# A change to a kernel

A Trainium2 kernel in raw Bass. Each change is traced through the code before it is run; then its result is given, and at the end why.

## The inputs

The reference program's inputs, by name, type and shape:

~~~text
x: float32 [16, 512, 256]
ctx_768: float32 [16, 1601, 192]
L0_xattn_Wq: float32 [256, 256]
L0_xattn_Wk: float32 [192, 256]
L0_xattn_Wv: float32 [192, 256]
L0_xattn_Wo: float32 [256, 256]
L0_xattn_bo: float32 [256]
L0_ffn_w_gate: float32 [704, 256]
L0_ffn_w_up: float32 [704, 256]
L0_ffn_w_down: float32 [256, 704]
~~~

## The kernel

This version passes the check below. Parts that the changes do not touch are left out, as marked.

~~~python
from contextlib import ExitStack
import concourse.bass as bass
from concourse import mybir
F32 = mybir.dt.float32
BF16 = mybir.dt.bfloat16
I32 = mybir.dt.int32
ALU = mybir.AluOpType
ACT = mybir.ActivationFunctionType
AX_X = mybir.AxisListType.X
P = 128
HEADS, HEAD_DIM = 16, 16
PER_GROUP = 4
PHASES = HEADS // PER_GROUP
D = HEADS * HEAD_DIM
NQ = 512
QT = NQ // P
BLOCK = 16
LN_EPS = 1e-5
SCORE_SCALE = HEAD_DIM ** -0.5
STACK = [(0, 0), (0, 1), (0, 2), (1, 0), (1, 1), (2, 0)]
SROWS = len(STACK) * HEAD_DIM
SHIFT = 3
TINY = 1e-12
BELOW_TIE = 1.0 - 2.0 ** -22
ROUNDER = 1.5 * 2.0 ** 22
EXPONENT_BITS = 0x7F800000
PIECES = 4
PIECE_FROM, PIECE_TO = 4, 22
def events(kind, key_tiles, h_pieces):
    half = 2 * key_tiles
    at = {}
    def put(h, *event):
        at.setdefault(h, []).append(event)
# ... lines 34 to 85 left out
        rounds = {h for h in at for e in at[h] if e[0] in ROUNDS}
        last = 0
        for earliest, event in pre:
# ... lines 89 to 97 left out
ROUNDS = {"heads_T", "out_proj", "xq_T", "gate_up", "h_T", "down", "heads_out", "maxima",
          "x_T", "ctx_T", "q_proj", "k_proj", "v_proj", "w_T", "bias"}
def build(nc, x, ctx_768, Wq, Wk, Wv, Wo, bo, w_gate, w_up, w_down, out):
    B = x.shape[0]
    NK, C = ctx_768.shape[1:]
    F = w_gate.shape[0]
    KEY_TILES = -(-NK // P)
    TAIL = NK - (KEY_TILES - 1) * P
    C1 = C - P
    FT = -(-F // P)
    FTAIL = F - (FT - 1) * P
    STEPS = PHASES * KEY_TILES
    HALF = 2 * KEY_TILES
    KW = NK + NK % 2
    V1 = HEAD_DIM + 1
    assert B % 2 == 0 and B >= 4 and D == 2 * P and KEY_TILES == 13 and FT == 6
    def key_rows(m):
        return P if m < KEY_TILES - 1 else TAIL
    def chunk(c):
        a = c * NQ
        return a, min(NQ, NK - a)
    CHUNKS = -(-NK // NQ)
    piece_at = [NK * c // PIECES for c in range(PIECES + 1)]
    NSCORES = PER_GROUP * KEY_TILES
    NPIECE = PER_GROUP * QT * PIECES
    GW = 256
    gate_w = [min(GW, F - j * GW) for j in range(-(-F // GW))]
    EVENTS = {kind: events(kind, KEY_TILES, len(gate_w)) for kind in ("first", "middle", "last", "tail")}
    PROLOGUE = ([("load_x",), ("load_ctx", 0), ("load_ctx", 1), ("bias",), ("ln1_stats",), ("ln1_apply",),
# ... lines 127 to 131 left out
    EARLY = len(PROLOGUE) - 7
    def order(kind):
        if kind == "start":
            return PROLOGUE + [("maxima", 0)]
        return [e for h in sorted(EVENTS[kind]) for e in EVENTS[kind][h]]
    ROUND = {k: {e: n for n, e in enumerate(e for e in order(k) if e[0] in ROUNDS)}
             for k in ("start", "first", "middle", "last", "tail")}
    R_START, R_FIRST, R_BODY = (len(ROUND[k]) for k in ("start", "first", "middle"))
    RING = 3
    def banks_free(n, per_group):
        if n >= RING:
            return n - RING + 1
        return max(b + 1 for b in range(per_group) if b % RING == n) - per_group
    assert R_START + R_FIRST >= R_BODY
    def transposes(event):
        return event[0] in ("x_T", "ctx_T", "xq_T", "h_T", "w_T", "heads_out", "heads_T", "maxima", "bias")
# ... lines 148 to 162 left out
        def put(cost, *item):
            seq.append(item)
            cycles.append(cost)
        def put_rounds(events):
            for e in events:
                if e[0] in ROUNDS:
                    for i, cost in enumerate(round_parts(e)):
                        put(cost, "round", e, i)
        def spread(group, first, end):
            total = sum(cycles[first:end])
            done, n, new = 0, 0, []
            for item, cost in zip(seq[first:end], cycles[first:end]):
                new.append((item, cost))
                done += cost
                while n < NPIECE and done * NPIECE >= total * (n + 1):
                    new.append((("piece", group, n), 0))
                    n += 1
            seq[first:end] = [item for item, _ in new]
            cycles[first:end] = [cost for _, cost in new]
# ... lines 182 to 216 left out
    SEQUENCE = {k: sequence(k) for k in ("start", "first", "middle", "last", "tail")}
    def count(batch, per, k):
        reg, n = batch
        return n * per + k if reg is None else reg * (2 * per) + (n * per + k)
    def later(batch, n):
        return batch[0], batch[1] + n
    def at_start(batch):
        return batch[0] is None and batch[1] == 0
    def index(batch):
        return count(batch, 1, 0)
    def rounds_before(kind, batch, event):
        n = ROUND[kind][event]
        if kind == "start":
            return n
        if kind == "first":
            return R_START + n
        extra = R_START + R_FIRST - R_BODY
        if kind == "tail":
            n += len(ROUND["last"])
            batch = later(batch, -1)
        return count(batch, R_BODY, extra + n)
    def rounds_until(kind, batch, event):
        n = rounds_before(kind, batch, event)
        return n + 1
    ctx = ExitStack()
    with ctx:
        def sb(name, shape, dt):
            return ctx.enter_context(nc.sbuf_tensor(name, shape, dt))
        def ps(name, shape, dt):
            return ctx.enter_context(nc.psum_tensor(name, shape, dt))
        def sem(name):
            return ctx.enter_context(nc.semaphore(name))
        k_stack = sb("k_stack", [SROWS + SHIFT, 2, PER_GROUP, KW], BF16)
        q_stack = sb("q_stack", [SROWS + SHIFT, 2, PER_GROUP, NQ], BF16)
# ... lines 251 to 253 left out
        probs = sb("probs", [P, 2, PER_GROUP, NQ], F32)
        piece_max = sb("piece_max", [P, PER_GROUP * QT, PIECES], F32)
# ... lines 256 to 258 left out
        neg_rows = sb("neg_rows", [SHIFT * PER_GROUP * QT, P], BF16)
# ... lines 260 to 267 left out
        x_T = sb("x_T", [P, 2, NQ], F32)
        ctx_in = sb("ctx_in", [P, 2, 4, C], F32)
        ctx_T = sb("ctx_T", [P, 2, KW], F32)
# ... lines 271 to 276 left out
        bias = sb("bias", [P, D], F32)
        bias_row = sb("bias_row", [1, D], F32)
        ones_row = sb("ones_row", [1, P], F32)
        resid = sb("resid", [P, QT, D], F32)
        heads_T = sb("heads_T", [P, 2, P], F32)
        x1 = sb("x1", [P, QT, D], F32)
# ... lines 283 to 286 left out
        xq_grid = sb("xq_grid", [P, D], F32)
        xq_small = sb("xq_small", [P, 3, D // BLOCK], F32)
        xq_T = sb("xq_T", [P, 2, P], F32)
        tanh_g = sb("tanh_g", [P, GW], F32)
        silu_g = sb("silu_g", [P, GW], F32)
        h = sb("h", [P, 2, F], F32)
        h_grid = sb("h_grid", [P, F], F32)
        h_small = sb("h_small", [P, 3, F // BLOCK], F32)
        h_T = sb("h_T", [P, FT, P], F32)
# ... lines 296 to 299 left out
        eps = sb("eps", [P, QT], F32)
        pause = sb("pause", [P, 1], F32)
        zeros = sb("zeros", [P, NQ], F32)
        piece_ps = ps("piece_ps", [P, RING, 512], F32)
        score_ps = ps("score_ps", [P, RING, 512], F32)
        out_ps = ps("out_ps", [P, 512], F32)
        work = ps("work", [P, 512], F32)
        work_filled = sem("work_filled")
        work_drained = sem("work_drained")
        scores_ready = sem("scores_ready")
        probs_ready = sem("probs_ready")
        pv_done = sem("pv_done")
        group_taken = sem("group_taken")
        pieces_ready = sem("pieces_ready")
        pieces_max = sem("pieces_max")
# ... lines 315 to 324 left out
        tanh_ready = sem("tanh_ready")
        silu_step = sem("silu_step")
# ... lines 327 to 341 left out
        y_free = [sem(f"y_free{i}") for i in range(2)]
        KSTACKED = 16 * len(STACK)
        block = ctx.enter_context(nc.Block())
        def run(eng, body):
            body("first", (None, 0))
            with eng.Fori(0, (B - 2) // 2) as i:
                body("middle", (i, 1))
                body("middle", (i, 2))
            body("last", (None, B - 1))
            body("tail", (None, B))
        def next_groups_batch(kind, batch, group):
            if kind == "start":
                return later(batch, 1)
            return batch if group else later(batch, 1)
        def at_step(batch, step):
            if step < 0:
                return later(batch, -1), PHASES - 1, KEY_TILES - 1
            return (batch,) + divmod(step, KEY_TILES)
        x_rows = x.rearrange("b (p t) d -> b p t d", t=QT)
        out_rows = out.rearrange("b (p t) d -> b p t d", t=QT)
        def resid_batch(kind, batch):
            return later(batch, -1)
        def w_view(i):
            if i < 6:
                return h[0:(P if i < FT - 1 else FTAIL), i % 2, 0:2 * D]
            return h[:, i % 2, :]
        @block.sync
        def _(sp):
# ... lines 370 to 375 left out
            def load_w(i):
                n = i % 2
                if i >= 2:
                    sp.wait_ge(work_filled, rounds_until("first", (None, 0), ("w_T", i - 2, 1 if i - 2 > 5 else 0)))
                if i < 6:
                    rows = P if i < FT - 1 else FTAIL
                    for u, w in enumerate((w_gate, w_up)):
                        sp.dma_start(h[0:rows, n, u * D:(u + 1) * D], w[i * P:i * P + rows, :]).then_inc(w_loaded[n], 16)
                else:
                    r = i - 6
                    sp.dma_start(h[:, n, :], w_down[r * P:(r + 1) * P, :]).then_inc(w_loaded[n], 16)
            def handle(kind, batch, event):
# ... lines 388 to 410 left out
                elif name == "stack":
# ... lines 412 to 420 left out
                    for j in range(PER_GROUP):
                        rows = slice((first + j) * HEAD_DIM, (first + j + 1) * HEAD_DIM)
                        for n, (qp, kp) in enumerate(STACK):
                            to = slice(n * HEAD_DIM, (n + 1) * HEAD_DIM)
                            sp.dma_start(q_stack[to, par, j, :], q_parts[rows, half, qp, :]).then_inc(q_stacked[par][j], 16)
                            sp.dma_start(k_stack[to, par, j, 0:NK], k_parts[rows, half, kp, 0:NK]).then_inc(k_stacked[par][j], 16)
                elif name == "maxima":
                    g = event[1]
                    sp.wait_ge(work_drained, rounds_until(kind, batch, event))
                    for n in range(SHIFT):
                        r = PER_GROUP * QT
                        if n == 1 and g % 2 and (g == 1 or kind != "last"):
# ... lines 433 to 436 left out
                    load_w(event[1] + 2)
                elif name == "down":
                    t = event[1]
                    sp.wait_ge(work_drained, rounds_until(kind, batch, event))
                    sp.dma_start(out_rows[index(resid_batch(kind, batch)), :, t, :], y[:, t % 2, :]).then_inc(y_free[t % 2], 16)
            def parts_split(of, half):
                sp.wait_ge(split_step, count(of, 4 * (CHUNKS + 1), 2 * (CHUNKS + 1) * (half + 1)))
            def body_before_done(kind, batch, start_event):
                if kind == "first":
                    sp.wait_ge(work_filled, rounds_until("start", None, start_event))
                elif kind != "start":
                    sp.wait_ge(scores_ready, count(batch, NSCORES * PHASES, 0))
# ... lines 449 to 452 left out
            def body(kind, batch):
                for _, es in sorted(EVENTS[kind].items()):
                    for e in es:
                        handle(kind, batch, e)
            run(sp, body)
            for n in range(2):
                sp.wait_ge(y_free[n], 16 * (B * QT // 2 + 1))
        @block.tensor
        def _(pe):
            def open_round(kind, batch, event):
                n = rounds_before(kind, batch, event)
                if not (isinstance(n, int) and n == 0):
                    pe.wait_ge(work_drained, n)
            def fill(kind, batch, event, part):
                nxt = (None, 0) if kind == "start" else later(batch, 1)
                old = later(batch, -1)
                name = event[0]
                if part == 0:
                    open_round(kind, batch, event)
                if name == "bias":
                    pe.wait_ge(proj_loaded, 7 * 16)
# ... lines 474 to 553 left out
            def scores(batch, g, m, j):
                par, r, n = g % 2, key_rows(m), PER_GROUP * m + j
                if n == 0:
                    if g == 0 and at_start(batch):
                        pe.wait_ge(cleared, 3)
                    pe.wait_ge(shift_loaded[par], count(batch, 96, 48 * (g // 2 + 1)))
                if not at_start(batch) or g or n >= RING:
                    pe.wait_ge(probs_ready, count(batch, NSCORES * PHASES, NSCORES * g + banks_free(n, NSCORES)))
                pe.matmul(score_ps[0:r, n % RING, :], k_stack[:, par, j, m * P:m * P + r],
                          q_stack[:, par, j, :], start=True, stop=True).then_inc(scores_ready, 1)
            def weighted(batch, g, m):
                r, step = key_rows(m), g * KEY_TILES + m
                pe.wait_ge(probs_ready, count(batch, NSCORES * PHASES, PER_GROUP * (step + 1)))
                if m == 0:
                    if g or not at_start(batch):
                        pe.wait_ge(group_taken, count(batch, PHASES, g))
                for j in range(PER_GROUP):
                    last = pe.matmul(out_ps[32 * j:32 * j + V1, :], v_ones[0:r, batch[1] % 2, m, PER_GROUP * g + j, :],
                                     probs[0:r, step % 2, j, :], start=(m == 0), stop=(m == KEY_TILES - 1))
                last.then_inc(pv_done, 1)
            def piece(batch, g, n):
                par = g % 2
                j, t, c = n // (QT * PIECES), n // PIECES % QT, n % PIECES
                if t == 0 and c == 0:
                    pe.wait_ge(k_stacked[par][j], count(batch, 2 * KSTACKED, KSTACKED * (g // 2 + 1)))
                    pe.wait_ge(q_stacked[par][j], count(batch, 2 * KSTACKED, KSTACKED * (g // 2 + 1)))
                if not at_start(batch) or g or n >= RING:
                    pe.wait_ge(pieces_max, count(batch, PHASES * NPIECE, g * NPIECE + banks_free(n, NPIECE)))
                lo, hi = piece_at[c], piece_at[c + 1]
                pe.matmul(piece_ps[:, n % RING, 0:hi - lo], q_stack[0:SROWS, par, j, t * P:(t + 1) * P],
                          k_stack[0:SROWS, par, j, lo:hi], start=True, stop=True).then_inc(pieces_ready, 1)
            def body(kind, batch):
                for what, *item in SEQUENCE[kind]:
                    if what == "round":
                        fill(kind, batch, *item)
                    elif what == "scores":
                        scores(*at_step(batch, item[0]), item[1])
                    elif what == "weighted":
                        weighted(*at_step(batch, item[0]))
                    elif what == "piece":
                        piece(next_groups_batch(kind, batch, item[0]), *item)
# ... lines 595 to 597 left out
        def _(act):
            def handle(kind, batch, event):
                nxt = (None, 0) if kind == "start" else later(batch, 1)
                old = later(batch, -1)
                name = event[0]
                if name not in ROUNDS or name in ("out_proj", "down", "heads_out"):
                    return
                act.wait_ge(work_filled, rounds_until(kind, batch, event))
                if name == "bias":
                    act.copy(bias[:], work[:, 0:D]).then_inc(work_drained, 1)
                elif name == "x_T":
                    act.copy(x_T[:, event[1], :], work[:]).then_inc(work_drained, 1)
                elif name == "ctx_T":
                    c, part = event[1:]
                    a, w = chunk(c)
                    lo = 0 if part == 0 else P - C1
                    act.copy(ctx_T[lo:P, part, a:a + w], work[lo:P, 0:w]).then_inc(work_drained, 1)
                elif name == "q_proj":
                    act.copy(q_parts[:, event[1], 0, :], work[:]).then_inc(part0_ready, 1)
                elif name == "k_proj":
                    e, c = event[1:]
                    a, w = chunk(c)
                    act.copy(k_parts[:, e, 0, a:a + w], work[:, 0:w]).then_inc(part0_ready, 1)
                elif name == "v_proj":
# ... lines 622 to 624 left out
                    if kind == "start" and m == 0:
                        act.wait_ge(const_ready, 9)
                    act.copy(v_ones[0:r, nxt[1] % 2, m:m + n, :, 0:HEAD_DIM],
                             work[0:r, 0:n * D].rearrange("p (m h d) -> p m h d", m=n, h=HEADS)).then_inc(work_drained, 1)
                elif name == "maxima":
                    n = SHIFT * PER_GROUP * QT
                    act.copy(neg_rows[:], work[0:n, 0:P // 2].bitcast(BF16)).then_inc(work_drained, 1)
                elif name == "heads_T":
                    act.copy(heads_T[:], work[:, 0:D].rearrange("p (k t) -> p k t", k=2)).then_inc(work_drained, 1)
                elif name == "xq_T":
                    act.copy(xq_T[:], work[:, 0:D].rearrange("p (k t) -> p k t", k=2)).then_inc(work_drained, 1)
                elif name == "gate_up":
                    w = gate_w[event[2]]
                    act.activation(tanh_g[:, 0:w], work[:, 0:w], ACT.Tanh, scale=0.5).then_inc(tanh_ready, 1)
                elif name in ("h_T", "w_T"):
                    i, part = event[1:]
                    if name == "w_T" and i < 6:
                        rows = P if i < FT - 1 else FTAIL
                        act.copy(wgu_T[:, :, :, i * P:i * P + rows].rearrange("p k u r -> p u k r"),
                                 work[:].rearrange("p (u k r) -> p u k r", u=2, k=2)[:, :, :, 0:rows]).then_inc(work_drained, 1)
                        return
                    to = h_T[:, :, :] if name == "h_T" else wd_T[:, :, (i - 6) * P:(i - 5) * P]
                    if part == 0:
                        act.copy(to[:, 0:4, :], work[:].rearrange("p (c t) -> p c t", c=4)).then_inc(work_drained, 1)
                    else:
                        act.copy(to[:, 4, :], work[:, 0:P])
                        act.copy(to[0:FTAIL, 5, :], work[0:FTAIL, P:2 * P]).then_inc(work_drained, 1)
            def exp(batch, g, m, j):
                r, step = key_rows(m), g * KEY_TILES + m
                act.wait_ge(scores_ready, count(batch, NSCORES * PHASES, PER_GROUP * step + j + 1))
                if j == 0 and (not at_start(batch) or step >= 2):
                    act.wait_ge(pv_done, count(batch, STEPS, step - 1))
                act.activation(probs[0:r, step % 2, j, :], score_ps[0:r, (PER_GROUP * m + j) % RING, :],
                               ACT.Exp, scale=SCORE_SCALE).then_inc(probs_ready, 1)
            def take_group(batch, g):
                act.wait_ge(pv_done, count(batch, STEPS, KEY_TILES * (g + 1)))
                act.copy(group_out[:], out_ps[:]).then_inc(group_taken, 1)
            def body(kind, batch):
                for what, *item in SEQUENCE[kind]:
                    if what == "round" and item[1] == 0:
                        handle(kind, batch, item[0])
                    elif what == "scores":
                        exp(*at_step(batch, item[0]), item[1])
                    elif what == "weighted":
                        of, g, m = at_step(batch, item[0])
                        if m == KEY_TILES - 1:
                            take_group(of, g)
            body("start", (None, -1))
            run(act, body)
        def fp4_blocks(ap):
            return ap.rearrange("p (n k) -> p n k", k=BLOCK)
        def over_block(ap, n):
            return ap.rearrange("p (n o) -> p n o", o=1).broadcast_to([ap.shape[0], n, BLOCK])
        @block.vector
        def _(dve):
            def fp4_max(src, small, done, base):
                amax, scale, inv = (small[:, i, :] for i in range(3))
                dve.tensor_reduce(amax, fp4_blocks(src), AX_X, ALU.max, apply_absolute_value=True).then_inc(done, 1)
                dve.wait_ge(done, base(1))
                dve.tensor_scalar(scale, amax, 1.0 / 6.0, TINY, ALU.mult, ALU.max).then_inc(done, 1)
                dve.wait_ge(done, base(2))
                dve.reciprocal(amax, scale).then_inc(done, 1)
                dve.wait_ge(done, base(3))
                dve.tensor_scalar(inv, amax, BELOW_TIE, None, ALU.mult).then_inc(done, 1)
            def fp4_scale(src, small, done, base):
                dve.wait_ge(done, base(4))
                n = src.shape[1] // BLOCK
                dve.tensor_tensor(fp4_blocks(src), fp4_blocks(src), over_block(small[:, 2, :], n), ALU.mult).then_inc(done, 1)
            def fp4_grid(src, grid, done, base):
                dve.wait_ge(done, base(5))
                dve.tensor_scalar(grid.bitcast(I32), src.bitcast(I32), EXPONENT_BITS, None, ALU.bitwise_and).then_inc(done, 1)
                dve.wait_ge(done, base(6))
                dve.tensor_scalar(grid, grid, 1.0, ROUNDER, ALU.max, ALU.mult).then_inc(done, 1)
            def handle(kind, batch, event):
                nxt = (None, 0) if kind == "start" else later(batch, 1)
                old = later(batch, -1)
                name = event[0]
                filled = (lambda: dve.wait_ge(work_filled, rounds_until(kind, batch, event)))
                if name == "ln1_stats":
                    dve.wait_ge(x_loaded, count(nxt, 16, 16))
                    for t in range(QT):
# ... lines 706 to 718 left out
                elif name in ("q_proj", "k_proj"):
# ... lines 720 to 725 left out
                    if not (kind == "start" and n < 2):
                        dve.wait_ge(split_step, count(nxt, 4 * (CHUNKS + 1), 2 * n - 2))
                    dve.tensor_tensor(rest[:, n % 2, 0:w], work[:, 0:w], parts[:, half, 0, a:a + w],
                                      ALU.subtract).then_inc(work_drained, 1)
                elif name == "max_parts":
                    g = event[1]
                    of = nxt if g == 0 else batch
# ... lines 733 to 743 left out
                elif name == "heads_out":
# ... lines 745 to 751 left out
                    to = heads[:, of[1] % 2, :, g * w:(g + 1) * w].rearrange("p t (j c) -> p t j c", j=PER_GROUP)
                    dve.tensor_tensor(to, v[:, :, :, 0:HEAD_DIM],
                                      inv_sum[:].rearrange("p t (j o) -> p t j o", o=1).broadcast_to([P, QT, PER_GROUP, HEAD_DIM]),
                                      ALU.mult).then_inc(work_drained, 1)
                elif name == "out_proj":
                    t = event[1]
                    filled()
                    dve.wait_ge(resid_ready, count(old, 1, 1))
                    dve.tensor_tensor(x1[:, t, :], work[:, 0:D], resid[:, t, :], ALU.add).then_inc(work_drained, 1)
                    dve.wait_ge(work_drained, rounds_until(kind, batch, event))
                    dve.bn_stats(stats2[:], x1[:, t, :]).then_inc(ln2_step, 1)
                    dve.wait_ge(ln2_step, count(old, 3 * QT, 3 * t + 1))
                    dve.memset(pause[:], 0.0)
                    dve.bn_aggr(mean_var2[:], stats2[:]).then_inc(ln2_step, 1)
# ... lines 766 to 775 left out
                elif name == "gate_up":
                    t, j = event[1:]
                    w, n = gate_w[j], len(gate_w)
                    dve.wait_ge(tanh_ready, count(old, n * QT, n * t + j + 1))
                    dve.scalar_tensor_tensor(out=silu_g[:, 0:w], in0=tanh_g[:, 0:w], scalar=1.0, in1=work[:, 0:w],
                                             op0=ALU.add, op1=ALU.mult).then_inc(silu_step, 1)
                    dve.wait_ge(silu_step, count(old, n * QT, n * t + j + 1))
                    dve.scalar_tensor_tensor(out=h[:, t % 2, j * GW:j * GW + w], in0=silu_g[:, 0:w], scalar=0.5,
                                             in1=work[:, GW:GW + w], op0=ALU.mult, op1=ALU.mult).then_inc(work_drained, 1)
                elif name in ("h_max", "h_scale", "h_grid"):
                    t = event[1]
                    base = (lambda k: count(old, 7 * QT, 7 * t + k))
                    src = h[:, t % 2, :]
                    if name == "h_max":
                        dve.wait_ge(work_drained, rounds_until(kind, batch, ("gate_up", t, len(gate_w) - 1)))
                        fp4_max(src, h_small, h_step, base)
                    elif name == "h_scale":
                        fp4_scale(src, h_small, h_step, base)
# ... lines 794 to 810 left out
                elif name == "down":
                    t = event[1]
                    filled()
                    dve.wait_ge(y_free[t % 2], count(old, 32, 16 * (t // 2 + 1)))
                    dve.tensor_tensor(y[:, t % 2, :], work[:, 0:D], x1[:, t, :], ALU.add).then_inc(work_drained, 1)
            def reduce_piece(batch, g, n):
                c = n % PIECES
                dve.wait_ge(pieces_ready, count(batch, PHASES * NPIECE, g * NPIECE + n + 1))
                dve.tensor_reduce(piece_max[:, n // PIECES, c:c + 1], piece_ps[:, n % RING, 0:piece_at[c + 1] - piece_at[c]],
                                  AX_X, ALU.max).then_inc(pieces_max, 1)
            dve.memset(out_ps[:], 0.0).then_inc(cleared, 1)
            dve.memset(neg_parts[:], 0.0).then_inc(cleared, 1)
            dve.memset(k_stack[SROWS:SROWS + SHIFT, :, :, :], 1.0).then_inc(cleared, 1)
            for n in range(2):
                dve.memset(y[:, n, :], 0.0).then_inc(y_free[n], 16)
            def body(kind, batch):
                drain = None
                for what, *item in SEQUENCE[kind]:
                    if what == "piece":
                        reduce_piece(next_groups_batch(kind, batch, item[0]), *item)
                    if drain and (what == "piece" or  what == "event" and item[0][0] not in ROUNDS
                                  or what == "round" and item[1] == 0):
                        handle(kind, batch, drain)
                        drain = None
                    if what == "event" and item[0][0] not in ROUNDS:
                        handle(kind, batch, item[0])
                    elif what == "round" and item[1] == len(round_parts(item[0])) - 1:
                        drain = item[0]
                if drain:
                    handle(kind, batch, drain)
# ... lines 841 to 843 left out
        def _(pool):
# ... lines 845 to 855 left out
            def fp4_round(src, grid, scale, ready, total, done, base):
                pool.wait_ge(ready, total)
                pool.tensor_tensor(src, src, grid, ALU.add).then_inc(done, 1)
                pool.wait_ge(done, base(1))
                pool.tensor_tensor(src, src, grid, ALU.subtract).then_inc(done, 1)
                pool.wait_ge(done, base(2))
                n = src.shape[1] // BLOCK
                pool.tensor_tensor(fp4_blocks(src), fp4_blocks(src), over_block(scale, n), ALU.mult).then_inc(done, 1)
            def handle(kind, batch, event):
# ... lines 865 to 872 left out
                elif name in ("q_proj", "k_proj"):
                    half = event[1]
                    if name == "q_proj":
                        n, a, w, parts = (CHUNKS + 1) * half, 0, NQ, q_parts
                    else:
                        n, (a, w), parts = (CHUNKS + 1) * half + 1 + event[2], chunk(event[2]), k_parts
                    pool.wait_ge(work_drained, rounds_until(kind, batch, event))
                    pool.tensor_tensor(parts[:, half, 1, a:a + w], rest[:, n % 2, 0:w], zeros[:, 0:w], ALU.add).then_inc(split_step, 1)
                    pool.wait_ge(split_step, count(nxt, 4 * (CHUNKS + 1), 2 * n + 1))
                    pool.tensor_tensor(parts[:, half, 2, a:a + w], rest[:, n % 2, 0:w], parts[:, half, 1, a:a + w],
                                       ALU.subtract).then_inc(split_step, 1)
                elif name == "load_resid":
                    pool.wait_ge(resid_loaded, count(old, 16, 16))
# ... lines 886 to 909 left out
            def body(kind, batch):
                for _, es in sorted(EVENTS[kind].items()):
                    for e in es:
                        handle(kind, batch, e)
            run(pool, body)
_INS = ["x", "ctx_768", "L0_xattn_Wq", "L0_xattn_Wk", "L0_xattn_Wv", "L0_xattn_Wo", "L0_xattn_bo",
        "L0_ffn_w_gate", "L0_ffn_w_up", "L0_ffn_w_down"]
def kernel(**inputs):
# ... lines 918 to 923 left out
    for name in _INS:
        a = _np.ascontiguousarray(inputs[name])
        arrays[f"in_{name}"] = a
        args.append(nc.dram_tensor(f"in_{name}", a.shape, _mybir.dt.from_np(a.dtype), kind="ExternalInput").ap())
    out = nc.dram_tensor("out_0", arrays["in_x"].shape, _mybir.dt.float32, kind="ExternalOutput").ap()
# ... lines 929 to 932 left out
~~~

## The check

Each version is built for the chip and then run in the instruction-level simulator with its race detector on. The run must end, and the outputs must be finite and agree with the reference within bounds. A version can fail by a data race, a semaphore race, a deadlock, NaN or inf, wrong values, a read of memory that it has not written, or a refusal by the build. The simulator fills memory that was never written with NaN and refuses most reads of bytes that still belong to an earlier tile.

## Change 1, to the kernel above

~~~diff
--- before.py
+++ after.py
@@ -137,11 +137,11 @@
     ROUND = {k: {e: n for n, e in enumerate(e for e in order(k) if e[0] in ROUNDS)}
              for k in ("start", "first", "middle", "last", "tail")}
     R_START, R_FIRST, R_BODY = (len(ROUND[k]) for k in ("start", "first", "middle"))
-    RING = 3
-    def banks_free(n, per_group):
-        if n >= RING:
-            return n - RING + 1
-        return max(b + 1 for b in range(per_group) if b % RING == n) - per_group
+    PIECE_RING, SCORE_RING = 3, 2
+    def banks_free(n, ring, per_group):
+        if n >= ring:
+            return n - ring + 1
+        return max(b + 1 for b in range(per_group) if b % ring == n) - per_group
     assert R_START + R_FIRST >= R_BODY
     def transposes(event):
         return event[0] in ("x_T", "ctx_T", "xq_T", "h_T", "w_T", "heads_out", "heads_T", "maxima", "bias")
@@ -224,20 +224,24 @@
         return batch[0] is None and batch[1] == 0
     def index(batch):
         return count(batch, 1, 0)
-    def rounds_before(kind, batch, event):
+    def round_number(kind, batch, event):
         n = ROUND[kind][event]
         if kind == "start":
-            return n
+            return (None, 0), n
         if kind == "first":
-            return R_START + n
-        extra = R_START + R_FIRST - R_BODY
-        if kind == "tail":
-            n += len(ROUND["last"])
-            batch = later(batch, -1)
-        return count(batch, R_BODY, extra + n)
+            return (None, 0), R_START + n
+        n += R_START + R_FIRST - R_BODY
+        return (later(batch, -1), n + len(ROUND["last"])) if kind == "tail" else (batch, n)
     def rounds_until(kind, batch, event):
-        n = rounds_before(kind, batch, event)
-        return n + 1
+        batch, k = round_number(kind, batch, event)
+        return count(batch, R_BODY, k + 1)
+    def work_bank(kind, batch, event):
+        (_, n), k = round_number(kind, batch, event)
+        return (n * R_BODY + k) % 2
+    def bank_rounds(kind, batch, event):
+        (reg, n), k = round_number(kind, batch, event)
+        k = (n * R_BODY + k) // 2
+        return k if reg is None else reg * R_BODY + k
     ctx = ExitStack()
     with ctx:
         def sb(name, shape, dt):
@@ -287,8 +291,8 @@
         xq_grid = sb("xq_grid", [P, D], F32)
         xq_small = sb("xq_small", [P, 3, D // BLOCK], F32)
         xq_T = sb("xq_T", [P, 2, P], F32)
-        tanh_g = sb("tanh_g", [P, GW], F32)
-        silu_g = sb("silu_g", [P, GW], F32)
+        tanh_g = sb("tanh_g", [P, 2, GW], F32)
+        silu_g = sb("silu_g", [P, 2, GW], F32)
         h = sb("h", [P, 2, F], F32)
         h_grid = sb("h_grid", [P, F], F32)
         h_small = sb("h_small", [P, 3, F // BLOCK], F32)
@@ -300,12 +304,12 @@
         eps = sb("eps", [P, QT], F32)
         pause = sb("pause", [P, 1], F32)
         zeros = sb("zeros", [P, NQ], F32)
-        piece_ps = ps("piece_ps", [P, RING, 512], F32)
-        score_ps = ps("score_ps", [P, RING, 512], F32)
+        piece_ps = ps("piece_ps", [P, PIECE_RING, 512], F32)
+        score_ps = ps("score_ps", [P, SCORE_RING, 512], F32)
         out_ps = ps("out_ps", [P, 512], F32)
-        work = ps("work", [P, 512], F32)
+        work_ps = ps("work", [P, 2, 512], F32)
         work_filled = sem("work_filled")
-        work_drained = sem("work_drained")
+        work_drained = [sem(f"work_drained{i}") for i in range(2)]
         scores_ready = sem("scores_ready")
         probs_ready = sem("probs_ready")
         pv_done = sem("pv_done")
@@ -342,6 +346,8 @@
         y_free = [sem(f"y_free{i}") for i in range(2)]
         KSTACKED = 16 * len(STACK)
         block = ctx.enter_context(nc.Block())
+        def drained(kind, batch, event):
+            return work_drained[work_bank(kind, batch, event)], bank_rounds(kind, batch, event) + 1
         def run(eng, body):
             body("first", (None, 0))
             with eng.Fori(0, (B - 2) // 2) as i:
@@ -426,7 +432,7 @@
                             sp.dma_start(k_stack[to, par, j, 0:NK], k_parts[rows, half, kp, 0:NK]).then_inc(k_stacked[par][j], 16)
                 elif name == "maxima":
                     g = event[1]
-                    sp.wait_ge(work_drained, rounds_until(kind, batch, event))
+                    sp.wait_ge(*drained(kind, batch, event))
                     for n in range(SHIFT):
                         r = PER_GROUP * QT
                         if n == 1 and g % 2 and (g == 1 or kind != "last"):
@@ -437,7 +443,7 @@
                     load_w(event[1] + 2)
                 elif name == "down":
                     t = event[1]
-                    sp.wait_ge(work_drained, rounds_until(kind, batch, event))
+                    sp.wait_ge(*drained(kind, batch, event))
                     sp.dma_start(out_rows[index(resid_batch(kind, batch)), :, t, :], y[:, t % 2, :]).then_inc(y_free[t % 2], 16)
             def parts_split(of, half):
                 sp.wait_ge(split_step, count(of, 4 * (CHUNKS + 1), 2 * (CHUNKS + 1) * (half + 1)))
@@ -459,14 +465,35 @@
                 sp.wait_ge(y_free[n], 16 * (B * QT // 2 + 1))
         @block.tensor
         def _(pe):
+            def operands(event):
+                name = event[0]
+                if name == "q_proj":
+                    return [("x_T", 0), ("x_T", 1)]
+                if name == "k_proj":
+                    return [("ctx_T", event[2], 0), ("ctx_T", event[2], 1)]
+                if name == "out_proj":
+                    return [("heads_T", event[1])]
+                if name == "heads_T":
+                    return [("heads_out", PHASES - 1)]
+                if name == "gate_up":
+                    return [("xq_T", event[1])]
+                if name == "down":
+                    return [("h_T", event[1], 0), ("h_T", event[1], 1)]
+                return []
             def open_round(kind, batch, event):
-                n = rounds_before(kind, batch, event)
-                if not (isinstance(n, int) and n == 0):
-                    pe.wait_ge(work_drained, n)
+                rounds = [round_number(kind, batch, e) for e in operands(event)]
+                last = {(n * R_BODY + k) % 2: ((reg, n), k + 1) for (reg, n), k in rounds}
+                (reg, n), k = round_number(kind, batch, event)
+                last[(n * R_BODY + k) % 2] = (reg, n), k - 1
+                for bank, ((reg, n), k) in sorted(last.items()):
+                    k = (n * R_BODY + k + 1) // 2
+                    if reg is not None or k:
+                        pe.wait_ge(work_drained[bank], k if reg is None else reg * R_BODY + k)
             def fill(kind, batch, event, part):
                 nxt = (None, 0) if kind == "start" else later(batch, 1)
                 old = later(batch, -1)
                 name = event[0]
+                work = work_ps[:, work_bank(kind, batch, event), :]
                 if part == 0:
                     open_round(kind, batch, event)
                 if name == "bias":
@@ -557,9 +584,9 @@
                     if g == 0 and at_start(batch):
                         pe.wait_ge(cleared, 3)
                     pe.wait_ge(shift_loaded[par], count(batch, 96, 48 * (g // 2 + 1)))
-                if not at_start(batch) or g or n >= RING:
-                    pe.wait_ge(probs_ready, count(batch, NSCORES * PHASES, NSCORES * g + banks_free(n, NSCORES)))
-                pe.matmul(score_ps[0:r, n % RING, :], k_stack[:, par, j, m * P:m * P + r],
+                if not at_start(batch) or g or n >= SCORE_RING:
+                    pe.wait_ge(probs_ready, count(batch, NSCORES * PHASES, NSCORES * g + banks_free(n, SCORE_RING, NSCORES)))
+                pe.matmul(score_ps[0:r, n % SCORE_RING, :], k_stack[:, par, j, m * P:m * P + r],
                           q_stack[:, par, j, :], start=True, stop=True).then_inc(scores_ready, 1)
             def weighted(batch, g, m):
                 r, step = key_rows(m), g * KEY_TILES + m
@@ -577,10 +604,10 @@
                 if t == 0 and c == 0:
                     pe.wait_ge(k_stacked[par][j], count(batch, 2 * KSTACKED, KSTACKED * (g // 2 + 1)))
                     pe.wait_ge(q_stacked[par][j], count(batch, 2 * KSTACKED, KSTACKED * (g // 2 + 1)))
-                if not at_start(batch) or g or n >= RING:
-                    pe.wait_ge(pieces_max, count(batch, PHASES * NPIECE, g * NPIECE + banks_free(n, NPIECE)))
+                if not at_start(batch) or g or n >= PIECE_RING:
+                    pe.wait_ge(pieces_max, count(batch, PHASES * NPIECE, g * NPIECE + banks_free(n, PIECE_RING, NPIECE)))
                 lo, hi = piece_at[c], piece_at[c + 1]
-                pe.matmul(piece_ps[:, n % RING, 0:hi - lo], q_stack[0:SROWS, par, j, t * P:(t + 1) * P],
+                pe.matmul(piece_ps[:, n % PIECE_RING, 0:hi - lo], q_stack[0:SROWS, par, j, t * P:(t + 1) * P],
                           k_stack[0:SROWS, par, j, lo:hi], start=True, stop=True).then_inc(pieces_ready, 1)
             def body(kind, batch):
                 for what, *item in SEQUENCE[kind]:
@@ -602,16 +629,18 @@
                 name = event[0]
                 if name not in ROUNDS or name in ("out_proj", "down", "heads_out"):
                     return
+                work = work_ps[:, work_bank(kind, batch, event), :]
+                this_drained = work_drained[work_bank(kind, batch, event)]
                 act.wait_ge(work_filled, rounds_until(kind, batch, event))
                 if name == "bias":
-                    act.copy(bias[:], work[:, 0:D]).then_inc(work_drained, 1)
+                    act.copy(bias[:], work[:, 0:D]).then_inc(this_drained, 1)
                 elif name == "x_T":
-                    act.copy(x_T[:, event[1], :], work[:]).then_inc(work_drained, 1)
+                    act.copy(x_T[:, event[1], :], work[:]).then_inc(this_drained, 1)
                 elif name == "ctx_T":
                     c, part = event[1:]
                     a, w = chunk(c)
                     lo = 0 if part == 0 else P - C1
-                    act.copy(ctx_T[lo:P, part, a:a + w], work[lo:P, 0:w]).then_inc(work_drained, 1)
+                    act.copy(ctx_T[lo:P, part, a:a + w], work[lo:P, 0:w]).then_inc(this_drained, 1)
                 elif name == "q_proj":
                     act.copy(q_parts[:, event[1], 0, :], work[:]).then_inc(part0_ready, 1)
                 elif name == "k_proj":
@@ -625,36 +654,39 @@
                     if kind == "start" and m == 0:
                         act.wait_ge(const_ready, 9)
                     act.copy(v_ones[0:r, nxt[1] % 2, m:m + n, :, 0:HEAD_DIM],
-                             work[0:r, 0:n * D].rearrange("p (m h d) -> p m h d", m=n, h=HEADS)).then_inc(work_drained, 1)
+                             work[0:r, 0:n * D].rearrange("p (m h d) -> p m h d", m=n, h=HEADS)).then_inc(this_drained, 1)
                 elif name == "maxima":
                     n = SHIFT * PER_GROUP * QT
-                    act.copy(neg_rows[:], work[0:n, 0:P // 2].bitcast(BF16)).then_inc(work_drained, 1)
+                    act.copy(neg_rows[:], work[0:n, 0:P // 2].bitcast(BF16)).then_inc(this_drained, 1)
                 elif name == "heads_T":
-                    act.copy(heads_T[:], work[:, 0:D].rearrange("p (k t) -> p k t", k=2)).then_inc(work_drained, 1)
+                    act.copy(heads_T[:], work[:, 0:D].rearrange("p (k t) -> p k t", k=2)).then_inc(this_drained, 1)
                 elif name == "xq_T":
-                    act.copy(xq_T[:], work[:, 0:D].rearrange("p (k t) -> p k t", k=2)).then_inc(work_drained, 1)
+                    act.copy(xq_T[:], work[:, 0:D].rearrange("p (k t) -> p k t", k=2)).then_inc(this_drained, 1)
                 elif name == "gate_up":
-                    w = gate_w[event[2]]
-                    act.activation(tanh_g[:, 0:w], work[:, 0:w], ACT.Tanh, scale=0.5).then_inc(tanh_ready, 1)
+                    t, j = event[1:]
+                    w, n = gate_w[j], len(gate_w)
+                    if n * t + j >= 2:
+                        act.wait_ge(silu_step, count(old, n * QT, n * t + j - 1))
+                    act.activation(tanh_g[:, (n * t + j) % 2, 0:w], work[:, 0:w], ACT.Tanh, scale=0.5).then_inc(tanh_ready, 1)
                 elif name in ("h_T", "w_T"):
                     i, part = event[1:]
                     if name == "w_T" and i < 6:
                         rows = P if i < FT - 1 else FTAIL
                         act.copy(wgu_T[:, :, :, i * P:i * P + rows].rearrange("p k u r -> p u k r"),
-                                 work[:].rearrange("p (u k r) -> p u k r", u=2, k=2)[:, :, :, 0:rows]).then_inc(work_drained, 1)
+                                 work[:].rearrange("p (u k r) -> p u k r", u=2, k=2)[:, :, :, 0:rows]).then_inc(this_drained, 1)
                         return
                     to = h_T[:, :, :] if name == "h_T" else wd_T[:, :, (i - 6) * P:(i - 5) * P]
                     if part == 0:
-                        act.copy(to[:, 0:4, :], work[:].rearrange("p (c t) -> p c t", c=4)).then_inc(work_drained, 1)
+                        act.copy(to[:, 0:4, :], work[:].rearrange("p (c t) -> p c t", c=4)).then_inc(this_drained, 1)
                     else:
                         act.copy(to[:, 4, :], work[:, 0:P])
-                        act.copy(to[0:FTAIL, 5, :], work[0:FTAIL, P:2 * P]).then_inc(work_drained, 1)
+                        act.copy(to[0:FTAIL, 5, :], work[0:FTAIL, P:2 * P]).then_inc(this_drained, 1)
             def exp(batch, g, m, j):
                 r, step = key_rows(m), g * KEY_TILES + m
                 act.wait_ge(scores_ready, count(batch, NSCORES * PHASES, PER_GROUP * step + j + 1))
                 if j == 0 and (not at_start(batch) or step >= 2):
                     act.wait_ge(pv_done, count(batch, STEPS, step - 1))
-                act.activation(probs[0:r, step % 2, j, :], score_ps[0:r, (PER_GROUP * m + j) % RING, :],
+                act.activation(probs[0:r, step % 2, j, :], score_ps[0:r, (PER_GROUP * m + j) % SCORE_RING, :],
                                ACT.Exp, scale=SCORE_SCALE).then_inc(probs_ready, 1)
             def take_group(batch, g):
                 act.wait_ge(pv_done, count(batch, STEPS, KEY_TILES * (g + 1)))
@@ -699,6 +731,9 @@
                 nxt = (None, 0) if kind == "start" else later(batch, 1)
                 old = later(batch, -1)
                 name = event[0]
+                if name in ROUNDS:
+                    work = work_ps[:, work_bank(kind, batch, event), :]
+                    this_drained = work_drained[work_bank(kind, batch, event)]
                 filled = (lambda: dve.wait_ge(work_filled, rounds_until(kind, batch, event)))
                 if name == "ln1_stats":
                     dve.wait_ge(x_loaded, count(nxt, 16, 16))
@@ -726,7 +761,7 @@
                     if not (kind == "start" and n < 2):
                         dve.wait_ge(split_step, count(nxt, 4 * (CHUNKS + 1), 2 * n - 2))
                     dve.tensor_tensor(rest[:, n % 2, 0:w], work[:, 0:w], parts[:, half, 0, a:a + w],
-                                      ALU.subtract).then_inc(work_drained, 1)
+                                      ALU.subtract).then_inc(this_drained, 1)
                 elif name == "max_parts":
                     g = event[1]
                     of = nxt if g == 0 else batch
@@ -752,13 +787,13 @@
                     to = heads[:, of[1] % 2, :, g * w:(g + 1) * w].rearrange("p t (j c) -> p t j c", j=PER_GROUP)
                     dve.tensor_tensor(to, v[:, :, :, 0:HEAD_DIM],
                                       inv_sum[:].rearrange("p t (j o) -> p t j o", o=1).broadcast_to([P, QT, PER_GROUP, HEAD_DIM]),
-                                      ALU.mult).then_inc(work_drained, 1)
+                                      ALU.mult).then_inc(this_drained, 1)
                 elif name == "out_proj":
                     t = event[1]
                     filled()
                     dve.wait_ge(resid_ready, count(old, 1, 1))
-                    dve.tensor_tensor(x1[:, t, :], work[:, 0:D], resid[:, t, :], ALU.add).then_inc(work_drained, 1)
-                    dve.wait_ge(work_drained, rounds_until(kind, batch, event))
+                    dve.tensor_tensor(x1[:, t, :], work[:, 0:D], resid[:, t, :], ALU.add).then_inc(this_drained, 1)
+                    dve.wait_ge(*drained(kind, batch, event))
                     dve.bn_stats(stats2[:], x1[:, t, :]).then_inc(ln2_step, 1)
                     dve.wait_ge(ln2_step, count(old, 3 * QT, 3 * t + 1))
                     dve.memset(pause[:], 0.0)
@@ -777,17 +812,18 @@
                     t, j = event[1:]
                     w, n = gate_w[j], len(gate_w)
                     dve.wait_ge(tanh_ready, count(old, n * QT, n * t + j + 1))
-                    dve.scalar_tensor_tensor(out=silu_g[:, 0:w], in0=tanh_g[:, 0:w], scalar=1.0, in1=work[:, 0:w],
+                    half = (n * t + j) % 2
+                    dve.scalar_tensor_tensor(out=silu_g[:, half, 0:w], in0=tanh_g[:, half, 0:w], scalar=1.0, in1=work[:, 0:w],
                                              op0=ALU.add, op1=ALU.mult).then_inc(silu_step, 1)
                     dve.wait_ge(silu_step, count(old, n * QT, n * t + j + 1))
-                    dve.scalar_tensor_tensor(out=h[:, t % 2, j * GW:j * GW + w], in0=silu_g[:, 0:w], scalar=0.5,
-                                             in1=work[:, GW:GW + w], op0=ALU.mult, op1=ALU.mult).then_inc(work_drained, 1)
+                    dve.scalar_tensor_tensor(out=h[:, t % 2, j * GW:j * GW + w], in0=silu_g[:, half, 0:w], scalar=0.5,
+                                             in1=work[:, GW:GW + w], op0=ALU.mult, op1=ALU.mult).then_inc(this_drained, 1)
                 elif name in ("h_max", "h_scale", "h_grid"):
                     t = event[1]
                     base = (lambda k: count(old, 7 * QT, 7 * t + k))
                     src = h[:, t % 2, :]
                     if name == "h_max":
-                        dve.wait_ge(work_drained, rounds_until(kind, batch, ("gate_up", t, len(gate_w) - 1)))
+                        dve.wait_ge(*drained(kind, batch, ("gate_up", t, len(gate_w) - 1)))
                         fp4_max(src, h_small, h_step, base)
                     elif name == "h_scale":
                         fp4_scale(src, h_small, h_step, base)
@@ -812,11 +848,11 @@
                     t = event[1]
                     filled()
                     dve.wait_ge(y_free[t % 2], count(old, 32, 16 * (t // 2 + 1)))
-                    dve.tensor_tensor(y[:, t % 2, :], work[:, 0:D], x1[:, t, :], ALU.add).then_inc(work_drained, 1)
+                    dve.tensor_tensor(y[:, t % 2, :], work[:, 0:D], x1[:, t, :], ALU.add).then_inc(this_drained, 1)
             def reduce_piece(batch, g, n):
                 c = n % PIECES
                 dve.wait_ge(pieces_ready, count(batch, PHASES * NPIECE, g * NPIECE + n + 1))
-                dve.tensor_reduce(piece_max[:, n // PIECES, c:c + 1], piece_ps[:, n % RING, 0:piece_at[c + 1] - piece_at[c]],
+                dve.tensor_reduce(piece_max[:, n // PIECES, c:c + 1], piece_ps[:, n % PIECE_RING, 0:piece_at[c + 1] - piece_at[c]],
                                   AX_X, ALU.max).then_inc(pieces_max, 1)
             dve.memset(out_ps[:], 0.0).then_inc(cleared, 1)
             dve.memset(neg_parts[:], 0.0).then_inc(cleared, 1)
@@ -876,7 +912,7 @@
                         n, a, w, parts = (CHUNKS + 1) * half, 0, NQ, q_parts
                     else:
                         n, (a, w), parts = (CHUNKS + 1) * half + 1 + event[2], chunk(event[2]), k_parts
-                    pool.wait_ge(work_drained, rounds_until(kind, batch, event))
+                    pool.wait_ge(*drained(kind, batch, event))
                     pool.tensor_tensor(parts[:, half, 1, a:a + w], rest[:, n % 2, 0:w], zeros[:, 0:w], ALU.add).then_inc(split_step, 1)
                     pool.wait_ge(split_step, count(nxt, 4 * (CHUNKS + 1), 2 * n + 1))
                     pool.tensor_tensor(parts[:, half, 2, a:a + w], rest[:, n % 2, 0:w], parts[:, half, 1, a:a + w],
~~~

### Trace

1. The diff, in order.
   - `RING = 3` becomes `PIECE_RING, SCORE_RING = 3, 2`; `banks_free` takes the ring.
   - `rounds_before` becomes `round_number`; `work_bank` and `bank_rounds` are new.
   - `tanh_g` and `silu_g` get two halves.
   - `score_ps` shrinks to 2 banks; `work` becomes `work_ps` with 2 banks; `work_drained` becomes two semaphores; `drained` is new.
   - SP waits (maxima, down) use `drained`.
   - PE: `operands`, a new `open_round`, a bank view `work` in `fill`; rings renamed in `scores` and `piece`.
   - ACT, DVE: bank view and `this_drained`; ACT `gate_up` gains a wait on `silu_step`.
   - DVE `out_proj` and `h_max`, and Pool q/k waits, use `drained`.

2. PSUM space. Each 512-column F32 row is 2 KiB, one bank. Before: 3 + 3 + 1 + 1 = 8. After: 3 + 2 + 1 + 2 = 8. The Trainium skill gives 8 banks per partition, so it fits exactly. The SBUF growth is 2 x 256 x 4 = 2048 bytes per partition; the total cannot be formed from printed lines.

3. Round numbering. Let K be the global round number. "start" gives K = n, "first" gives R_START + n. Middle batch (i, 1) gives `n*R_BODY + R_START + R_FIRST - R_BODY + n_event`, so body 1 begins at R_START + R_FIRST. Each trip adds `reg * 2 * R_BODY`, an even number, so the parity `(n * R_BODY + k) % 2` is the same on every trip, even with R_BODY odd. `bank_rounds` returns K // 2 plus `reg * R_BODY`, the exact count of earlier rounds of that parity. K=0 gives 0, K=1 gives 0, K=2 gives 1. `drained` adds one. The tail adds `len(ROUND["last"])` on batch B-1, as before. Counts agree.

4. `open_round` for the own bank. It stores exclusive end k-1, then takes `(n * R_BODY + k + 1) // 2`, which is K // 2. K=0: end -1, value 0, no wait. K=1: 0, no wait. K=2: 1, so round 0 is drained. K=7: 3, rounds 1, 3, 5 drained. Correct for refilling the bank. For an operand at K', end K'+1 gives (K'+2)//2 = K'//2 + 1, which includes that round.

5. Can the dictionary lose a needed operand wait? Operands in one bank overwrite each other in list order, the later round last (part 0 before part 1). The own-bank entry replaces an operand of that bank, but that operand is at most K-2, which the own-bank wait covers. Nothing is lost.

6. What did the old wait cover that the new one omits? The old one waited for every round below K. PE waited at K-1 for K-3 and at K for K-2, so only round K-1 is uncovered unless listed. Listed are x_T for q_proj, ctx_T for k_proj, heads_out for heads_T, heads_T for out_proj, xq_T for gate_up, h_T for down. `v_proj` also presumably reads `ctx_T` and returns []. It would matter only if a v_proj directly followed the ctx_T it needs, with no k_proj between. The event order and `fill` body are left out, so this is not settled; the shown lines do not establish a fault.

7. Write-after-read on single buffers: `heads_T`, `xq_T`, `h_T`, `x_T`. ACT overwrites only after `work_filled` of the new transpose round. MATMULs complete in program order by the Trainium skill, so an earlier reading round is finished then. That closes it without the drain semaphore.

8. Increments by different engines on one `work_drained[bank]`. Round K may drain on ACT and K+2 on DVE, but K+2 is filled only after the wait for K's increment. So increments within a bank are ordered. Rounds K and K+1 may drain in either order, and they use different semaphores. No value can be met by another increment.

9. ACT and DVE on PSUM together: K and K+1 lie in different banks, so a matmul into one and a read of the other do not collide. Within one bank, `q_proj` and `k_proj` are read by ACT and then DVE; the lines of DVE's `part0_ready` wait are left out and untouched. For gate_up DVE waits `tanh_ready`.

10. `tanh_g`: with r = 3t + j, 12 rounds per batch (FT = 6 gives three widths). ACT at r waits `silu_step` r-1, so r=2 waits 1: the first silu op has read half 0. r=11 waits 10, covering r=9. For r=0 and 1 the earlier batch's rounds are far below K-2, drained, and DVE's drain increment follows its silu op. `silu_g`: r-2 must be drained before r is filled, hence before `tanh_ready` r+1. Both halves are safe.

11. `h_max` reads `h` columns of j=0, 1, 2, but now waits on only the bank of j=2. If the rounds are adjacent, j=1 is in the other bank. Is its write unordered? It is on DVE before j=2's write, and the awaited increment hangs on that later DVE write; the Trainium skill calls the VectorE queue strict FIFO and has the next op start after the pipe empties. The wait therefore covers it. ACT's `to[:, 4, :]` copy, published by only the next copy's increment, has the same form.

12. Score ring of 2. Score n waits for n-1 probs, that is exp n-2, the previous user of bank n % 2. First two scores of a later group: per_group 52, n=0 gives max b+1 = 51, minus 52 = -1; n=1 gives 0. Bank 0 was last used by 50, bank 1 by 51; right. `exp` uses `% SCORE_RING` on the same index, and 52 is even.

13. Can the smaller ring deadlock? ACT drains a round at its part 0, waiting for the last part's `work_filled`, while PE may interleave scores between the parts. If ACT has done exp s, PE may issue s+1 and s+2 before needing exp s+1. Three scores between first and last part would now hang where ring 3 allowed them. `sequence` and `round_parts` are left out, so the number is unknown. This is the open risk.

14. Pool and SP waits. `rest[n % 2]` is still guarded by `split_step` 2n-2 on DVE. SP's maxima wait and the `load_w` wait on `work_filled` keep absolute counts: `rounds_until` returns K+1. Names: DVE `work` is bound for every round event, which are the printed users.

15. Weighing. The counts, parities, rings and reused buffers close. The riskiest new access is a matmul reading an operand drained in round K-1, closed for listed rounds by the `last` entries in `open_round`. Left open are v_proj's neighbour and scores inside a round, both in unprinted lines. The forecast is a pass, with deadlock and a data race as the alternatives.

Verdict before the run: it passes the check (chance of passing: 71 in 100).

### Result

The version passed the check.

## Why change 1 passed

A near version failed with a data race:

~~~text
RaceCondition: Single-core race (core 0)
WRITE(silu_g) without proper synchronization with prior op READ(silu_g) which is DVE instruction #6519, but this WRITE is only synchronized with DVE instructions through #6518.
Prior Instruction I-18065 : DVE TensorScalarPtr wait:S[silu_step]>=178 out=[dt.float32@h_set+704:[[1408, 128], [1, 256]]] in=[dt.float32@silu_g_set:[[256, 128], [1, 256]], 0.5, dt.float32@work_set+256:[[1024, 128], [1, 256]]] op0=AluOpType.mult reverse0=False op1=AluOpType.mult reverse1=False apply_transpose=False is_tensor_scalar_addr=False is_scalar_tensor_tensor=True is_tensor_tensor_scan=False negate_second_output=False  update:S[work_drained0]++1
[cut]
~~~

From that version to this one:

~~~diff
--- before.py
+++ after.py
@@ -292,6 +292,6 @@
         xq_small = sb("xq_small", [P, 3, D // BLOCK], F32)
         xq_T = sb("xq_T", [P, 2, P], F32)
-        tanh_g = sb("tanh_g", [P, GW], F32)
-        silu_g = sb("silu_g", [P, GW], F32)
+        tanh_g = sb("tanh_g", [P, 2, GW], F32)
+        silu_g = sb("silu_g", [P, 2, GW], F32)
         h = sb("h", [P, 2, F], F32)
         h_grid = sb("h_grid", [P, F], F32)
@@ -666,7 +666,7 @@
                     t, j = event[1:]
                     w, n = gate_w[j], len(gate_w)
-                    if t or j:
-                        act.wait_ge(silu_step, count(old, n * QT, n * t + j))
-                    act.activation(tanh_g[:, 0:w], work[:, 0:w], ACT.Tanh, scale=0.5).then_inc(tanh_ready, 1)
+                    if n * t + j >= 2:
+                        act.wait_ge(silu_step, count(old, n * QT, n * t + j - 1))
+                    act.activation(tanh_g[:, (n * t + j) % 2, 0:w], work[:, 0:w], ACT.Tanh, scale=0.5).then_inc(tanh_ready, 1)
                 elif name in ("h_T", "w_T"):
                     i, part = event[1:]
@@ -813,8 +813,9 @@
                     w, n = gate_w[j], len(gate_w)
                     dve.wait_ge(tanh_ready, count(old, n * QT, n * t + j + 1))
-                    dve.scalar_tensor_tensor(out=silu_g[:, 0:w], in0=tanh_g[:, 0:w], scalar=1.0, in1=work[:, 0:w],
+                    half = (n * t + j) % 2
+                    dve.scalar_tensor_tensor(out=silu_g[:, half, 0:w], in0=tanh_g[:, half, 0:w], scalar=1.0, in1=work[:, 0:w],
                                              op0=ALU.add, op1=ALU.mult).then_inc(silu_step, 1)
                     dve.wait_ge(silu_step, count(old, n * QT, n * t + j + 1))
-                    dve.scalar_tensor_tensor(out=h[:, t % 2, j * GW:j * GW + w], in0=silu_g[:, 0:w], scalar=0.5,
+                    dve.scalar_tensor_tensor(out=h[:, t % 2, j * GW:j * GW + w], in0=silu_g[:, half, 0:w], scalar=0.5,
                                              in1=work[:, GW:GW + w], op0=ALU.mult, op1=ALU.mult).then_inc(this_drained, 1)
                 elif name in ("h_max", "h_scale", "h_grid"):
~~~

The weakest place is `silu_g` in `gate_up`. The first DVE op writes it; the second reads it, and that read's own increment is on `this_drained`. With two work banks, the next `gate_up` round may use the other bank and need not wait for that drain.

The near run shows this. `silu_step>=178` is 14*12+10, so r=9 (t=3, j=0, matching `h_set+704`). Before r=10's tanh, ACT waited `silu_step` 178, which reaches only r=9's first op, likely #6518. Reader #6519 updates `work_drained0`. The cut message omits the writer; likely it is r=10's first op, waiting `tanh_ready` 179.

Here `silu_g[:, half, 0:w]` puts r=10 in the other half. Half r%2 returns at r+2. PE opens that round only after all rounds up to K-2 drained, through `last[(n * R_BODY + k) % 2] = (reg, n), k - 1` and PE's earlier waits. `work_filled` and `tanh_ready` carry this to DVE. The old kernel's single bank, waiting for every earlier drain, protected one `silu_g`.

The rule, from the message: a DVE rewrite must be synchronized with the prior DVE read, even on the one engine.

The trace in hindsight. Step 10 decided it: "r-2 must be drained before r is filled" is the chain that keeps `silu_g` safe, and its numbers recount. Step 15 ranked a matmul operand as riskiest, although the near run failed at `silu_g`.

Step 11's inference from "next op start after the pipe empties" is false support: the Trainium skill's VectorE page calls the DRAIN no data-visibility fence. Its conclusion stands, since j=2's last write waits on `silu_step` from a DVE op after j=1's write.

Step 14 is wrong that SP's maxima wait keeps an absolute count. The diff makes it `sp.wait_ge(*drained(kind, batch, event))`, a count per bank, as step 1 lists; of the two waits named there, only the `load_w` wait on `work_filled` keeps the absolute count. The maxima wait is still right, because `drained` returns the semaphore of the round's own bank with that bank's count.

Steps 6 and 13 rested on left-out lines. In the simulator the pass settles both: no `v_proj` race and no hang with two score banks. The chip was not run.

To carry over. When a single work bank becomes two, check each single scratch buffer whose last read is published only by the drain semaphore: the next round may now rewrite it without that wait, even on the same engine.
